# A change to a kernel

A Trainium2 kernel in raw Bass. Each change is traced through the code before it is run; then its result is given, and at the end why.

## The inputs

From the reference program:

~~~python
kernel_name = 'mk_early_fusion_d1_tok_img1024_r4_79979d'
~~~

The reference program's inputs, by name, type and shape:

~~~text
x: float32 [16, 3, 96, 96]
txt: float32 [16, 77, 256]
L0_tok_W: float32 [768, 256]
L0_tok_b: float32 [256]
L0_tok_cls_token: float32 [1, 1, 256]
L0_tok_pos_embedding: float32 [1, 37, 256]
L0_tok_gamma: float32 [256]
L0_tok_beta: float32 [256]
L0_attn_W_dq: float32 [128, 256]
L0_attn_W_uq: float32 [256, 128]
L0_attn_W_dkv: float32 [128, 256]
L0_attn_W_uk: float32 [256, 128]
L0_attn_W_uv: float32 [256, 128]
L0_attn_W_o: float32 [256, 256]
L0_ffn_w_gate: float32 [1024, 256]
L0_ffn_w_up: float32 [1024, 256]
L0_ffn_w_down: float32 [256, 1024]
~~~

## The kernel

This version passes the check below. Parts that the changes do not touch are left out, as marked.

~~~python
from contextlib import ExitStack
import concourse.bass as bass
from concourse import mybir
F32 = mybir.dt.float32
BF16 = mybir.dt.bfloat16
ALU = mybir.AluOpType
ACT = mybir.ActivationFunctionType
AX_X = mybir.AxisListType.X
P = 128
BATCH = 16
PAIRS = BATCH // 2
PATCH = 16
# ... lines 13 to 16 left out
T = IMG + TXT
E = 256
EK = E // P
PK = 3 * PATCH * PATCH // P
B_AT = 64
ROWS = B_AT + IMG
# ... lines 23 to 29 stand in the diff
EPS = 1e-5
TINY = 1e-5
# ... lines 32 to 39 stand in the diff
        def psum(name, shape):
            return ctx.enter_context(nc.psum_tensor(name, shape, F32))
        def sem(name):
# ... lines 43 to 50 stand in the diff
        gam = sb("gam", [P, E])
# ... lines 52 to 65 stand in the diff
        wg = sb("wg", [P, EK, INNER], BF16)
        wu = sb("wu", [P, EK, INNER], BF16)
        wd = sb("wd", [P, IK, E], BF16)
        ones = sb("ones", [P, P])
        eps_t = sb("eps_t", [P, 2])
        w_abs = sb("w_abs", [P, 4])
        w_mean = sb("w_mean", [P, 4])
# ... lines 73 to 85 left out
        a_ve = sb("a_ve", [P, 2])
# ... lines 87 to 99 stand in the diff
        f_mv = sb("f_mv", [P, 2])
        f_ve = sb("f_ve", [P, 1])
        f_rs = sb("f_rs", [P, 1])
        fx = sb("fx", [P, E])
        fq = sb("fq", [P, E])
        fqb = sb("fqb", [P, E], BF16)
        fxT = sb("fxT", [P, EK, T], BF16)
        xs = sb("xs", [P, 8])
        hs = sb("hs", [P, 8])
        th = sb("th", [P, 2, HALF])
        ga = sb("ga", [P, 2, HALF])
        hid = sb("hid", [P, INNER])
        hq = sb("hq", [P, INNER])
# ... lines 113 to 119 stand in the diff
        M1 = psum("M1", [P, 512])
# ... lines 121 to 126 stand in the diff
        ld_row = sem("ld_row")
        ld_attn = sem("ld_attn")
# ... lines 129 to 133 left out
        set_pool = sem("set_pool")
        zero_rows = sem("zero_rows")
        wq_ps = sem("wq_ps")
# ... lines 137 to 142 stand in the diff
        wstep = sem("wstep")
# ... lines 144 to 156 left out
        s_ars = sem("s_ars")
# ... lines 158 to 175 stand in the diff
        s_rsum = sem("s_rsum")
# ... lines 177 to 188 left out
        s_gu_ps = sem("s_gu_ps")
        s_th = sem("s_th")
        s_ga = sem("s_ga")
        s_hid = sem("s_hid")
# ... lines 193 to 195 left out
        s_hT_ps = sem("s_hT_ps")
# ... lines 197 to 203 stand in the diff
        block = ctx.enter_context(nc.Block())
        @block.sync
        def _(sp):
            sp.dma_start(pat[:], patches[0]).then_inc(ld_pat, 16)
            sp.dma_start(w_emb[:], tok_w.rearrange("(k p) e -> p k e", p=P)).then_inc(ld_tok, 16)
# ... lines 209 to 215 stand in the diff
            sp.dma_start(wg_f[:].rearrange("p (k e) -> p k e", k=EK),
                         w_gateT.rearrange("(k p) e -> p k e", p=P)).then_inc(ld_ffn, 16)
            sp.dma_start(wu_f[:].rearrange("p (k e) -> p k e", k=EK),
                         w_upT.rearrange("(k p) e -> p k e", p=P)).then_inc(ld_ffn, 16)
            sp.dma_start(wd_f[:].rearrange("p (k e) -> p k e", k=IK),
                         w_downT.rearrange("(k p) e -> p k e", p=P)).then_inc(ld_ffn, 16)
            def load_patches(i):
                sp.wait_ge(s_emb_ps, i)
# ... lines 224 to 241 left out
            sp.wait_ge(stored, PAIRS * 64)
        @block.gpsimd
        def _(pool):
            pool.memset(tokbias[:], 0.0).then_inc(zero_rows, 1)
# ... lines 246 to 252 stand in the diff
            def embed(i):
                pool.wait_ge(s_emv, i + 1)
                pool.tensor_tensor(e_ve[0:ROWS], e_mv[0:ROWS, 1:2], eps_t[0:ROWS, 0:1], ALU.add).then_inc(s_eve, 1)
                pool.wait_ge(s_eve, i + 1)
                pool.tensor_tensor(e_rs[0:ROWS], e_ve[0:ROWS], nhalf[0:ROWS, 0:1], ALU.pow).then_inc(s_ers, 1)
            def ln1(i):
                pool.wait_ge(s_amv, i * 2 + 2)
# ... lines 260 to 265 stand in the diff
                pool.wait_ge(s_fve, i * 2 + x + 1)
# ... lines 267 to 290 stand in the diff
                act.dma_start(tokbias[at + 1:at + IMG],
                              tok_b.rearrange("(o e) -> o e", o=1).broadcast_to([NPATCH, E])).then_inc(ld_row, 16)
                act.dma_start(posrow[at:at + IMG], pos[0]).then_inc(ld_row, 16)
            act.dma_start(gam[:], gamma.rearrange("(o e) -> o e", o=1).broadcast_to([P, E])).then_inc(ld_tok, 16)
            act.dma_start(bet[:], beta.rearrange("(o e) -> o e", o=1).broadcast_to([P, E])).then_inc(ld_tok, 16)
            hp = h[:].rearrange("p (i x) e -> p i x e", x=2)
            tp = txt.rearrange("(i x) t e -> t i x e", x=2)
            act.dma_start(hp[IMG:T, :, 0], tp[:, :, 0]).then_inc(ld_txt, 16)
# ... lines 299 to 321 stand in the diff
                         M0[0:T].rearrange("p (x h d) -> p x h d", x=2, h=HEADS)).then_inc(s_v, 1)
            def exp(i, x):
                for n in range(2):
                    act.wait_ge(s_st_ps, (i * 2 + x) * 2 + n + 1)
                    if not (i is 0 and x == 0):
# ... lines 327 to 363 stand in the diff
            with act.Fori(1, PAIRS) as i:
                iteration(i)
            ffn(PAIRS - 1, 0)
            ffn(PAIRS - 1, 1)
        @block.vector
        def _(dve):
            dve.wait_ge(ld_row, N_ROW)
            dve.tensor_tensor(tokbias[0:ROWS], tokbias[0:ROWS], posrow[0:ROWS], ALU.add).then_inc(set_dve, 1)
            def embed_stats(i):
                dve.wait_ge(s_emb_ps, i + 1)
                dve.tensor_tensor(emb[0:ROWS], emb_ps[0:ROWS], tokbias[0:ROWS], ALU.add).then_inc(s_emb, 1)
                dve.wait_ge(ld_txt, N_TXT)
                dve.wait_ge(s_emb, i + 1)
                dve.bn_stats(e_st[0:ROWS], emb[0:ROWS]).then_inc(s_est, 1)
                dve.wait_ge(ld_txt, N_TXT)
                dve.wait_ge(s_est, i + 1)
                dve.bn_aggr(e_mv[0:ROWS], e_st[0:ROWS]).then_inc(s_emv, 1)
            def embed_norm(i):
                dve.wait_ge(s_ers, i + 1)
                dve.tensor_scalar(embn[0:ROWS], emb[0:ROWS], e_mv[0:ROWS, 0:1], e_rs[0:ROWS, 0:1],
                                  ALU.subtract, ALU.mult).then_inc(s_embn, 1)
                dve.wait_ge(s_embn, i + 1)
                dve.tensor_tensor(emb[0:ROWS], embn[0:ROWS], gam[0:ROWS], ALU.mult).then_inc(s_embg, 1)
                dve.wait_ge(s_embg, i + 1)
                for x, at in ((0, 0), (1, B_AT)):
                    dve.tensor_tensor(hrow(i, x, at, at + IMG), emb[at:at + IMG], bet[at:at + IMG],
                                      ALU.add).then_inc(s_h[x], 1)
            def ln1_stats(i):
# ... lines 392 to 395 left out
                for x in range(2):
                    dve.wait_ge(ld_txt, N_TXT)
                    dve.wait_ge(s_ast[x], i + 1)
                    dve.bn_aggr(a_mv[0:T, x], a_st[0:T, x]).then_inc(s_amv, 1)
            def ln1_norm(i):
                dve.wait_ge(s_ars, i + 1)
                if i is not 0:
                    dve.wait_ge(s_xnT_ps, i)
# ... lines 404 to 432 stand in the diff
                dve.wait_ge(s_rsum, i * 2 + x + 1)
                dve.tensor_tensor(y[0:T].rearrange("p (h d) -> p h d", h=HEADS), Y_ps[0:T, :, 0:HS],
                                  rsum[0:T].rearrange("p (h o) -> p h o", o=1).broadcast_to([T, HEADS, HS]),
                                  ALU.mult).then_inc(s_y, 1)
                dve.wait_ge(s_y, i * 2 + x + 1)
                dve.tensor_tensor(hrow(i, x), hrow(i, x), y[0:T], ALU.add).then_inc(s_h2, 1)
# ... lines 439 to 446 left out
            def ffn_in(i, x):
# ... lines 448 to 458 left out
                dve.tensor_scalar(xs[0:T, 3:4], xs[0:T, 1:2], xs[0:T, 1:2], w_fac[0:T, 1:2],
                                  ALU.mult, ALU.mult).then_inc(s_xs, 1)
                dve.wait_ge(s_xs, n * 6 + 3)
                dve.tensor_scalar(xs[0:T, 5:6], xs[0:T, 4:5], QMAX, None, ALU.mult).then_inc(s_xs, 1)
                dve.wait_ge(s_xs, n * 6 + 6)
                dve.tensor_scalar(fq[0:T], fx[0:T], xs[0:T, 5:6], MAGIC, ALU.mult, ALU.add).then_inc(s_fq, 1)
                dve.wait_ge(s_fq, n + 1)
                dve.tensor_scalar(fqb[0:T], fq[0:T], MAGIC, None, ALU.subtract).then_inc(s_fqb, 1)
# ... lines 467 to 481 stand in the diff
                dve.tensor_reduce(hs[0:T, 0:1], hid[0:T], AX_X, ALU.max, apply_absolute_value=True).then_inc(s_hs, 1)
                dve.wait_ge(s_hs, n * 5 + 1)
                dve.tensor_scalar(hs[0:T, 1:2], hs[0:T, 0:1], xs[0:T, 3:4], TINY, ALU.mult, ALU.max).then_inc(s_hs, 1)
# ... lines 485 to 487 left out
                dve.tensor_scalar(hs[0:T, 4:5], hs[0:T, 2:3], xs[0:T, 3:4], QMAX, ALU.mult, ALU.mult).then_inc(s_hs, 1)
                dve.tensor_scalar(hs[0:T, 5:6], hs[0:T, 1:2], w_fac[0:T, 2:3], None, ALU.mult).then_inc(s_hs, 1)
            def hidden_int(i, x):
                n = i * 2 + x
                dve.wait_ge(s_hq, n + 1)
                dve.tensor_scalar(hqb[0:T], hq[0:T], MAGIC, None, ALU.subtract).then_inc(s_hqb, 1)
            def ffn_out(i, x):
                n = i * 2 + x
                dve.wait_ge(s_d_ps, n + 1)
                dve.wait_ge(s_hs, n * 5 + 5)
                if i is not 0:
                    dve.wait_ge(stored, i * 64)
                dve.scalar_tensor_tensor(res[0:T, x], D_ps[0:T], hs[0:T, 5:6], hrow(i, x),
                                         ALU.mult, ALU.add).then_inc(s_res, 1)
            dve.wait_ge(set_dve, 1)
            dve.wait_ge(ld_tok, 3 * 16)
            embed_stats(0)
            embed_norm(0)
# ... lines 506 to 523 stand in the diff
                dve.tensor_scalar(w[:], w[:], w_inv[:, n:n + 1], MAGIC, ALU.mult, ALU.add).then_inc(wstep, 1)
                dve.wait_ge(wstep, 2 * n + 1)
                dve.tensor_scalar(flat, w[:], MAGIC, 1.0, ALU.subtract, ALU.min).then_inc(wstep, 1)
                dve.wait_ge(wstep, 2 * n + 2)
# ... lines 528 to 540 stand in the diff
            ln1_stats(1)
# ... lines 542 to 582 stand in the diff
            ffn(PAIRS - 1, 0)
            ln2_stats(PAIRS - 1, 1)
            ffn(PAIRS - 1, 1)
        @block.tensor
        def _(pe):
            def transpose_xn(i):
                pe.wait_ge(s_xn, i * 2 + 2)
                if i is not 0:
                    pe.wait_ge(s_y, i * 2)
                for x in range(2):
                    for k in range(EK):
# ... lines 594 to 671 stand in the diff
                pe.wait_ge(ld_pat, (i + 1) * 16)
                for k in range(PK):
                    mm = pe.matmul(emb_ps[0:ROWS], pat[:, k], w_emb[:, k], start=k == 0, stop=k == PK - 1)
                mm.then_inc(s_emb_ps, 1)
            def transpose_fx(i, x):
                n = i * 2 + x
                pe.wait_ge(s_fqb, n + 1)
                if not (i is 0 and x == 0):
                    pe.wait_ge(s_hT, n)
                for k in range(EK):
                    mm = pe.transpose(fT_ps[:, k * T:(k + 1) * T], fqb[0:T, k * P:(k + 1) * P], ident_h[0:T, 0:T])
                mm.then_inc(s_fxT_ps, 1)
            def gate_up(i, x, n):
# ... lines 685 to 691 left out
                for ps, w in ((G_ps, wg), (U_ps, wu)):
                    for k in range(EK):
                        mm = pe.matmul(ps[0:T], fxT[:, k], w[:, k, n * HALF:(n + 1) * HALF],
                                       start=k == 0, stop=k == EK - 1)
                mm.then_inc(s_gu_ps, 1)
            def transpose_hid(i, x):
                pe.wait_ge(s_hqb, i * 2 + x + 1)
                for k in range(IK):
                    mm = pe.transpose(fT_ps[:, k * T:(k + 1) * T], hqb[0:T, k * P:(k + 1) * P], ident_h[0:T, 0:T])
                mm.then_inc(s_hT_ps, 1)
            def down(i, x):
                pe.wait_ge(s_hT, i * 2 + x + 1)
# ... lines 704 to 776 stand in the diff
            for x in range(2):
                transpose_fx(PAIRS - 1, x)
                gate_up(PAIRS - 1, x, 0)
                gate_up(PAIRS - 1, x, 1)
                transpose_hid(PAIRS - 1, x)
                down(PAIRS - 1, x)
def kernel(x, txt, L0_tok_W, L0_tok_b, L0_tok_cls_token, L0_tok_pos_embedding, L0_tok_gamma, L0_tok_beta,
# ... lines 784 to 789 left out
    img = np.asarray(x).reshape(PAIRS, 2, 3, SIDE, PATCH, SIDE, PATCH).transpose(0, 1, 2, 4, 6, 3, 5)
    img = img.reshape(PAIRS, 2, PK, P, NPATCH).transpose(0, 3, 2, 1, 4)
    patches = np.zeros((PAIRS, P, PK, ROWS), img.dtype)
    patches[..., 1:IMG] = img[:, :, :, 0]
# ... lines 794 to 818 stand in the diff
    args = {k: nc.dram_tensor(k, v.shape, mybir.dt.from_np(v.dtype), kind="ExternalInput").ap()
            for k, v in arrays.items()}
    out = nc.dram_tensor("out", (BATCH, T, E), F32, kind="ExternalOutput").ap()
    fusion_kernel(nc, out=out, **args)
    r = run(nc, [arrays], core_ids=[0])
    return r.results[0]["out"]
~~~

## The check

Each version is built for the chip and then run in the instruction-level simulator with its race detector on. The run must end, and the outputs must be finite and agree with the reference within bounds. A version can fail by a data race, a semaphore race, a deadlock, NaN or inf, wrong values, a read of memory that it has not written, or a refusal by the build. The simulator fills memory that was never written with NaN and refuses most reads of bytes that still belong to an earlier tile.

## Change 1, to the kernel above

~~~diff
--- before.py
+++ after.py
@@ -23,7 +23,11 @@
 HEADS = 16
 HS = E // HEADS
 LAT = 128
-GROUPS = 4
+BANKS = 4
+HPB = HEADS // BANKS
+PARTS = 3
+COPIES = 8
+SHIFT = P - T
 INNER = 1024
 IK = INNER // P
 HALF = INNER // 2
@@ -32,8 +36,8 @@
 QMAX = 127.0
 MAGIC = 1.5 * 2.0 ** 23
 NEG = -1e30
-def fusion_kernel(nc, patches, txt, tok_w, tok_b, cls, pos, gamma, beta, w_dq, w_uqT, w_dkvT, w_uk,
-                  w_uv, w_oT, w_gateT, w_upT, w_downT, identity, masks, head_cols, out):
+def fusion_kernel(nc, patches, txt, tok_w, tok_b, cls, pos, gamma, beta, w_dq, w_uqT, w_dkv, w_uk,
+                  w_uv, w_oT, w_gateT, w_upT, w_downT, identity, masks, out):
     with ExitStack() as ctx:
         def sb(name, shape, dt=F32):
             return ctx.enter_context(nc.sbuf_tensor(name, shape, dt))
@@ -43,8 +47,9 @@
             return ctx.enter_context(nc.semaphore(name))
         ident = sb("ident", [P, P])
         ident_h = sb("ident_h", [P, P], BF16)
-        mask_sb = sb("mask_sb", [P, 4, T], BF16)
-        hcol = sb("hcol", [P, 8])
+        picks = sb("picks", [P, BANKS + 1, P], BF16)
+        mask_sb = sb("mask_sb", [P, 2, T], BF16)
+        maxmask = sb("maxmask", [P, 2, HPB, T], BF16)
         w_emb = sb("w_emb", [P, PK, E])
         tokbias = sb("tokbias", [P, E])
         posrow = sb("posrow", [P, E])
@@ -52,14 +57,13 @@
         bet = sb("bet", [P, E])
         dq_sb = sb("dq_sb", [P, E])
         uqT_sb = sb("uqT_sb", [P, E])
-        dkvT_sb = sb("dkvT_sb", [P, EK, LAT])
+        dkv_sb = sb("dkv_sb", [P, E])
         uk_sb = sb("uk_sb", [P, EK, LAT])
         uv_sb = sb("uv_sb", [P, EK, LAT])
         oT_sb = sb("oT_sb", [P, EK, E])
-        wq = sb("wq", [P, EK, E])
         wqT = sb("wqT", [P, EK, E])
-        k_eff = sb("k_eff", [P, E])
-        v_eff = sb("v_eff", [P, E])
+        kv_eff = sb("kv_eff", [P, 2 * E])
+        w_qkv = sb("w_qkv", [P, EK, 3 * E])
         wg_f = sb("wg_f", [P, EK * INNER])
         wu_f = sb("wu_f", [P, EK * INNER])
         wd_f = sb("wd_f", [P, IK * E])
@@ -87,13 +91,14 @@
         a_rs = sb("a_rs", [P, 2])
         xn = sb("xn", [P, 2, E])
         xnT = sb("xnT", [P, EK, 2 * T])
-        ckvT = sb("ckvT", [P, 2 * T])
-        qT = sb("qT", [P, 2, EK, 2 * T])
-        kT = sb("kT", [P, 2, EK, 2 * T])
+        stk = sb("stk", [P, 2, 2, HEADS, COPIES, HS], BF16)
+        rest = sb("rest", [P, 2, 2 * E])
+        stT = sb("stT", [P, 2, 2, 8 * T + SHIFT], BF16)
         vone = sb("vone", [P, 2, HEADS, HS + 1])
-        nmax = sb("nmax", [P, EK, 2 * P])
-        qm = sb("qm", [P, 2, EK, T])
-        prob = sb("prob", [P, GROUPS, 4, T])
+        nmax = sb("nmax", [P, HEADS])
+        nmax_r = sb("nmax_r", [P, HEADS])
+        nmax_p = sb("nmax_p", [P, HPB, BANKS, PARTS], BF16)
+        prob = sb("prob", [P, BANKS, 4, T])
         rsum = sb("rsum", [P, HEADS])
         y = sb("y", [P, E])
         f_st = sb("f_st", [P, 6])
@@ -113,7 +118,7 @@
         hqb = sb("hqb", [P, INNER], BF16)
         hT = sb("hT", [P, IK, T], BF16)
         res = sb("res", [P, 2, E])
-        S_ps = psum("S_ps", [P, GROUPS, 512])
+        S_ps = psum("S_ps", [P, BANKS, 512])
         G_ps = psum("G_ps", [P, 512])
         U_ps = psum("U_ps", [P, 512])
         M0 = psum("M0", [P, 512])
@@ -121,6 +126,8 @@
         fT_ps = G_ps[:, :].bitcast(BF16)
         D_ps = U_ps[:, 0:E]
         emb_ps = M1[:, 0:E]
+        St_ps = S_ps[:].rearrange("p j n -> p (j n)").bitcast(BF16).rearrange("p (j n) -> p j n", j=BANKS)
+        M1_h = M1[:, :].bitcast(BF16)
         Y_ps = M0[:, 0:HEADS * (HS + 1)].rearrange("p (h d) -> p h d", h=HEADS)
         ld_const = sem("ld_const")
         ld_tok = sem("ld_tok")
@@ -137,6 +144,8 @@
         wq_sb = sem("wq_sb")
         keff_ps = sem("keff_ps")
         keff_sb = sem("keff_sb")
+        wkv_ps = sem("wkv_ps")
+        wkv_sb = sem("wkv_sb")
         wabs = sem("wabs")
         wsum = sem("wsum")
         wscale = sem("wscale")
@@ -158,18 +167,20 @@
         s_xn = sem("s_xn")
         s_xnT_ps = sem("s_xnT_ps")
         s_xnT = sem("s_xnT")
-        s_q_ps = sem("s_q_ps")
-        s_ckv_ps = sem("s_ckv_ps")
-        s_ckv = sem("s_ckv")
-        s_q = sem("s_q")
-        s_k_ps = sem("s_k_ps")
-        s_k = sem("s_k")
+        s_qk_ps = sem("s_qk_ps")
+        s_parta = sem("s_parta")
+        s_rest = sem("s_rest")
+        s_partb = sem("s_partb")
+        s_partc = sem("s_partc")
+        s_stk_ps = sem("s_stk_ps")
+        s_stk = sem("s_stk")
         s_v_ps = sem("s_v_ps")
         s_v = sem("s_v")
         s_s_ps = sem("s_s_ps")
         s_nmax = sem("s_nmax")
         s_nmT_ps = sem("s_nmT_ps")
-        s_qm = sem("s_qm")
+        s_nmp = sem("s_nmp")
+        s_nmT = sem("s_nmT")
         s_st_ps = sem("s_st_ps")
         s_prob = sem("s_prob")
         s_y_ps = sem("s_y_ps")
@@ -197,7 +208,7 @@
         s_hT = sem("s_hT")
         s_d_ps = sem("s_d_ps")
         s_res = sem("s_res")
-        N_CONST, N_TOK, N_ROW, N_ATTN, N_FFN, N_TXT = 64, 16, 96, 96, 48, 48
+        N_CONST, N_TOK, N_ROW, N_ATTN, N_FFN, N_TXT = 80, 16, 96, 96, 48, 48
         ZERO_ROWS = 2
         def hrow(i, x, a=0, b=T):
             return h[a:b, bass.ds(i * 2 + x, 1), :].rearrange("p o e -> p (o e)")
@@ -209,7 +220,7 @@
             sp.dma_start(ident[:], identity).then_inc(ld_const, 16)
             sp.dma_start(dq_sb[:], w_dq).then_inc(ld_attn, 16)
             sp.dma_start(uqT_sb[:], w_uqT).then_inc(ld_attn, 16)
-            sp.dma_start(dkvT_sb[:], w_dkvT.rearrange("(k p) e -> p k e", p=P)).then_inc(ld_attn, 16)
+            sp.dma_start(dkv_sb[:], w_dkv).then_inc(ld_attn, 16)
             sp.dma_start(uk_sb[:], w_uk.rearrange("(k p) e -> p k e", p=P)).then_inc(ld_attn, 16)
             sp.dma_start(uv_sb[:], w_uv.rearrange("(k p) e -> p k e", p=P)).then_inc(ld_attn, 16)
             sp.dma_start(oT_sb[:], w_oT.rearrange("(k p) e -> p k e", p=P)).then_inc(ld_attn, 16)
@@ -246,7 +257,7 @@
             pool.memset(posrow[:], 0.0).then_inc(zero_rows, 1)
             pool.memset(nhalf[:], -0.5).then_inc(set_pool, 1)
             pool.memset(ones[:], 1.0).then_inc(set_pool, 1)
-            pool.memset(nmax[:], 0.0).then_inc(set_pool, 1)
+            pool.memset(stT[:], 0.0).then_inc(set_pool, 1)
             pool.memset(vone[:], 1.0).then_inc(set_pool, 1)
             pool.memset(eps_t[:], EPS).then_inc(set_pool, 1)
             pool.wait_ge(set_pool, 5)
@@ -260,6 +271,16 @@
                 pool.tensor_tensor(a_ve[0:T], a_mv[0:T, :, 1], eps_t[0:T], ALU.add).then_inc(s_ave, 1)
                 pool.wait_ge(s_ave, i + 1)
                 pool.tensor_tensor(a_rs[0:T], a_ve[0:T], nhalf[0:T], ALU.pow).then_inc(s_ars, 1)
+            def part_c(i, x):
+                n = i * 2 + x
+                pool.wait_ge(s_partb, n * 2 + 2)
+                r = rest[0:T, x].rearrange("p (s h o d) -> p s h o d", s=2, h=HEADS, o=1)
+                pool.tensor_tensor(stk[0:T, x, 0, :, 6:8], r[:, 0].broadcast_to([T, HEADS, 2, HS]),
+                                   stk[0:T, x, 0, :, 3:4].broadcast_to([T, HEADS, 2, HS]),
+                                   ALU.subtract).then_inc(s_partc, 1)
+                pool.tensor_tensor(stk[0:T, x, 1, :, 2:6:3], r[:, 1].broadcast_to([T, HEADS, 2, HS]),
+                                   stk[0:T, x, 1, :, 1:2].broadcast_to([T, HEADS, 2, HS]),
+                                   ALU.subtract).then_inc(s_partc, 1)
             def ln2(i, x):
                 pool.wait_ge(s_fmv, i * 2 + x + 1)
                 pool.tensor_tensor(f_ve[0:T], f_mv[0:T, 1:2], eps_t[0:T, 0:1], ALU.add).then_inc(s_fve, 1)
@@ -267,24 +288,32 @@
                 pool.tensor_tensor(f_rs[0:T], f_ve[0:T], nhalf[0:T, 0:1], ALU.pow).then_inc(s_frs, 1)
             def iteration(i):
                 ln2(i - 1, 0)
+                part_c(i, 0)
+                part_c(i, 1)
+                ln2(i - 1, 1)
                 embed(i + 1)
-                ln2(i - 1, 1)
                 ln1(i + 1)
             embed(0)
             ln1(0)
+            part_c(0, 0)
+            part_c(0, 1)
             embed(1)
             ln1(1)
             with pool.Fori(1, PAIRS - 1) as i:
                 iteration(i)
             ln2(PAIRS - 2, 0)
+            part_c(PAIRS - 1, 0)
+            part_c(PAIRS - 1, 1)
             ln2(PAIRS - 2, 1)
             ln2(PAIRS - 1, 0)
             ln2(PAIRS - 1, 1)
         @block.scalar
         def _(act):
             act.dma_start(ident_h[:], masks[:, 0:P]).then_inc(ld_const, 16)
-            act.dma_start(mask_sb[:], masks[:, P:P + 4 * T].rearrange("p (m t) -> p m t", m=4)).then_inc(ld_const, 16)
-            act.dma_start(hcol[:], head_cols).then_inc(ld_const, 16)
+            act.dma_start(picks[:], masks[:, P:P * (BANKS + 2)].rearrange("p (m t) -> p m t", t=P)).then_inc(ld_const, 16)
+            m = masks[:, P * (BANKS + 2):].rearrange("p (x m t) -> p x m t", x=2, t=T)
+            act.dma_start(mask_sb[:], m[:, :, 0]).then_inc(ld_const, 16)
+            act.dma_start(maxmask[:], m[:, :, 1:]).then_inc(ld_const, 16)
             act.wait_ge(zero_rows, ZERO_ROWS)
             for at in (0, B_AT):
                 act.dma_start(tokbias[at:at + 1], cls[0]).then_inc(ld_row, 16)
@@ -299,23 +328,36 @@
             act.dma_start(hp[0:B_AT, :, 1], tp[0:B_AT, :, 1]).then_inc(ld_txt, 16)
             act.dma_start(hp[ROWS:T, :, 1], tp[B_AT:TXT, :, 1]).then_inc(ld_txt, 16)
             act.wait_ge(wq_ps, 1)
-            act.copy(wq[:].rearrange("p k e -> p (k e)"), M0[:]).then_inc(wq_sb, 1)
-            act.copy(wqT[:].rearrange("p k e -> p (k e)"), M1[:]).then_inc(wq_sb, 1)
+            act.activation(w_qkv[:, :, 0:E], G_ps[:].rearrange("p (k e) -> p k e", k=EK), ACT.Copy,
+                           scale=HS ** -0.5).then_inc(wq_sb, 1)
+            act.copy(wqT[:].rearrange("p k e -> p (k e)"), U_ps[:]).then_inc(wq_sb, 1)
             act.wait_ge(keff_ps, 1)
-            act.copy(k_eff[:], M0[:, 0:E]).then_inc(keff_sb, 1)
-            act.copy(v_eff[:], M0[:, E:2 * E]).then_inc(keff_sb, 1)
+            act.copy(kv_eff[:], G_ps[:]).then_inc(keff_sb, 1)
+            act.wait_ge(wkv_ps, 1)
+            act.copy(w_qkv[:, 0, E:3 * E], U_ps[:]).then_inc(wkv_sb, 1)
+            act.wait_ge(wkv_ps, 2)
+            act.copy(w_qkv[:, 1, E:3 * E], G_ps[:]).then_inc(wkv_sb, 1)
             def evac_xnT(i):
                 act.wait_ge(s_xnT_ps, i + 1)
                 act.copy(xnT[:].rearrange("p k t -> p (k t)"), M0[:, 0:EK * 2 * T]).then_inc(s_xnT, 1)
-            def evac_ckv_q(i):
-                act.wait_ge(s_ckv_ps, i + 1)
-                act.copy(ckvT[:], M0[:, 0:2 * T]).then_inc(s_ckv, 1)
-                act.wait_ge(s_q_ps, i + 1)
-                if i is not 0:
-                    act.wait_ge(s_st_ps, (i * 2) * 2)
-                for odd in range(2):
-                    act.activation(qT[:, odd].rearrange("p k t -> p (k t)"), M1[:, 0:EK * 2 * T], ACT.Copy,
-                                   scale=hcol[:, odd:odd + 1]).then_inc(s_q, 1)
+            def part_a(i, x):
+                act.wait_ge(s_qk_ps, i * 2 + x + 1)
+                q = M1[0:T].rearrange("p (s h o d) -> p s h o d", s=2, h=HEADS, o=1)
+                act.copy(stk[0:T, x, 0, :, 0:3], q[:, 0].broadcast_to([T, HEADS, 3, HS])).then_inc(s_parta, 1)
+                act.copy(stk[0:T, x, 1, :, 0:7:3], q[:, 1].broadcast_to([T, HEADS, 3, HS])).then_inc(s_parta, 1)
+            def part_b(i, x):
+                act.wait_ge(s_rest, i * 2 + x + 1)
+                r = rest[0:T, x].rearrange("p (s h o d) -> p s h o d", s=2, h=HEADS, o=1)
+                act.copy(stk[0:T, x, 0, :, 3:6], r[:, 0].broadcast_to([T, HEADS, 3, HS])).then_inc(s_partb, 1)
+                act.copy(stk[0:T, x, 1, :, 1:8:3], r[:, 1].broadcast_to([T, HEADS, 3, HS])).then_inc(s_partb, 1)
+            def evac_stack(i, x):
+                for n in range(4):
+                    act.wait_ge(s_stk_ps, (i * 2 + x) * 4 + n + 1)
+                    act.copy(stT[:, n % 2, n // 2, 0:8 * T], St_ps[:, n, 0:8 * T]).then_inc(s_stk, 1)
+            def evac_max(i, x):
+                act.wait_ge(s_nmT_ps, i * 2 + x + 1)
+                act.copy(maxmask[0:BANKS * PARTS, x].rearrange("p c t -> p (c t)"),
+                         M1_h[0:BANKS * PARTS, 0:HPB * T]).then_inc(s_nmT, 1)
             def evac_v(i):
                 act.wait_ge(s_v_ps, i + 1)
                 act.copy(vone[0:T, :, :, 0:HS],
@@ -327,37 +369,50 @@
                         act.wait_ge(s_y_ps, i * 2 + x)
                     act.activation(prob[0:T, 2 * n:2 * n + 2].rearrange("p g c t -> p g (c t)"),
                                    S_ps[0:T, 2 * n:2 * n + 2, 0:4 * T], ACT.Exp).then_inc(s_prob, 1)
-            def tanh(i, x):
-                for n in range(2):
-                    c = (i * 2 + x) * 2 + n
-                    act.wait_ge(s_gu_ps, c + 1)
-                    act.activation(th[0:T, n], G_ps[0:T], ACT.Tanh, scale=xs[0:T, 2:3]).then_inc(s_th, 1)
+            def tanh(i, x, n):
+                act.wait_ge(s_gu_ps, (i * 2 + x) * 2 + n + 1)
+                act.activation(th[0:T, n], G_ps[0:T], ACT.Tanh, scale=xs[0:T, 2:3]).then_inc(s_th, 1)
             def evac_hT(i, x):
                 act.wait_ge(s_hT_ps, i * 2 + x + 1)
                 act.copy(hT[:].rearrange("p k t -> p (k t)"), fT_ps[:, 0:IK * T]).then_inc(s_hT, 1)
             def quant(i, x):
                 act.wait_ge(s_hs, (i * 2 + x) * 5 + 4)
                 act.activation(hq[0:T], hid[0:T], ACT.Copy, scale=hs[0:T, 4:5], bias=MAGIC).then_inc(s_hq, 1)
-            def attn_front(i):
-                evac_xnT(i)
-                evac_ckv_q(i)
-                evac_v(i)
-            attn_front(0)
+            evac_xnT(0)
+            part_a(0, 0)
+            evac_v(0)
+            part_b(0, 0)
+            part_a(0, 1)
+            part_b(0, 1)
+            evac_stack(0, 0)
+            evac_max(0, 0)
             exp(0, 0)
+            evac_stack(0, 1)
+            evac_max(0, 1)
             exp(0, 1)
             def ffn(i, x):
-                tanh(i, x)
+                tanh(i, x, 0)
+                tanh(i, x, 1)
                 quant(i, x)
                 evac_hT(i, x)
             def iteration(i):
                 evac_xnT(i)
-                evac_ckv_q(i)
-                tanh(i - 1, 0)
+                part_a(i, 0)
                 evac_v(i)
+                part_b(i, 0)
+                part_a(i, 1)
+                tanh(i - 1, 0, 0)
+                part_b(i, 1)
+                tanh(i - 1, 0, 1)
+                evac_stack(i, 0)
+                quant(i - 1, 0)
+                evac_max(i, 0)
                 exp(i, 0)
-                quant(i - 1, 0)
                 evac_hT(i - 1, 0)
-                tanh(i - 1, 1)
+                evac_stack(i, 1)
+                tanh(i - 1, 1, 0)
+                evac_max(i, 1)
+                tanh(i - 1, 1, 1)
                 exp(i, 1)
                 quant(i - 1, 1)
                 evac_hT(i - 1, 1)
@@ -404,29 +459,31 @@
                 for x in range(2):
                     dve.tensor_scalar(xn[0:T, x], hrow(i, x), a_mv[0:T, x, 0:1], a_rs[0:T, x:x + 1],
                                       ALU.subtract, ALU.mult).then_inc(s_xn, 1)
-            def evac_k(i):
-                dve.wait_ge(s_k_ps, i + 1)
-                for odd in range(2):
-                    dve.tensor_scalar(kT[:, odd].rearrange("p k t -> p (k t)"), M1[:, 0:EK * 2 * T],
-                                      hcol[:, 2 + odd:3 + odd], hcol[:, 4 + odd:5 + odd],
-                                      ALU.mult, ALU.add).then_inc(s_k, 1)
+            def take_rest(i, x):
+                n = i * 2 + x
+                dve.wait_ge(s_parta, n * 2 + 2)
+                dve.tensor_tensor(rest[0:T, x].rearrange("p (s h d) -> p s h d", s=2, h=HEADS),
+                                  M1[0:T].rearrange("p (s h d) -> p s h d", s=2, h=HEADS),
+                                  stk[0:T, x, :, :, 0], ALU.subtract).then_inc(s_rest, 1)
             def row_max(i, x):
-                for j in range(GROUPS):
+                for j in range(BANKS):
                     dve.wait_ge(s_s_ps, (i * 2 + x) * 4 + j + 1)
-                    if j == 0 and not (i is 0 and x == 0):
-                        dve.wait_ge(s_nmT_ps, i * 2 + x)
-                    c = 32 * j + HS
-                    dve.tensor_reduce(nmax[0:T, :, c:c + P - HS + 1:P - HS],
-                                      S_ps[0:T, j, 0:4 * T].rearrange("p (b o k) -> p b o k", b=2, o=2),
+                    dve.tensor_reduce(nmax[0:T, j * HPB:(j + 1) * HPB],
+                                      S_ps[0:T, j, 0:HPB * T].rearrange("p (c k) -> p c k", c=HPB),
                                       AX_X, ALU.max, negate=True).then_inc(s_nmax, 1)
-            def add_max(i, x):
-                dve.wait_ge(s_nmT_ps, i * 2 + x + 1)
-                if not (i is 0 and x == 0):
-                    dve.wait_ge(s_st_ps, (i * 2 + x) * 2)
-                for odd in range(2):
-                    dve.tensor_tensor(qm[:, odd],
-                                      M1[:, 0:4 * T].rearrange("p (b o t) -> p b o t", b=2, o=2)[:, :, odd],
-                                      qT[:, odd, :, x * T:(x + 1) * T], ALU.add).then_inc(s_qm, 1)
+            def split_max(i, x):
+                n = i * 2 + x
+                dve.wait_ge(s_nmax, n * 4 + 4)
+                whole = nmax[0:T].rearrange("p (j c) -> p j c", j=BANKS)
+                left = nmax_r[0:T].rearrange("p (j c) -> p j c", j=BANKS)
+                a, b, c = (nmax_p[0:T, :, :, k].rearrange("p c j -> p j c") for k in range(PARTS))
+                dve.tensor_copy(a, whole).then_inc(s_nmp, 1)
+                dve.wait_ge(s_nmp, n * 4 + 1)
+                dve.tensor_tensor(left, whole, a, ALU.subtract).then_inc(s_nmp, 1)
+                dve.wait_ge(s_nmp, n * 4 + 2)
+                dve.tensor_copy(b, left).then_inc(s_nmp, 1)
+                dve.wait_ge(s_nmp, n * 4 + 3)
+                dve.tensor_tensor(c, left, b, ALU.subtract).then_inc(s_nmp, 1)
             def attn_out(i, x):
                 dve.wait_ge(s_y_ps, i * 2 + x + 1)
                 dve.reciprocal(rsum[0:T], Y_ps[0:T, :, HS]).then_inc(s_rsum, 1)
@@ -467,15 +524,13 @@
             def evac_fxT(i, x):
                 dve.wait_ge(s_fxT_ps, i * 2 + x + 1)
                 dve.tensor_copy(fxT[:].rearrange("p k t -> p (k t)"), fT_ps[:, 0:EK * T]).then_inc(s_fxT, 1)
-            def gate_up(i, x):
-                for n in range(2):
-                    c = (i * 2 + x) * 2 + n
-                    dve.wait_ge(s_th, c + 1)
-                    dve.scalar_tensor_tensor(ga[0:T, n], th[0:T, n], 1.0, G_ps[0:T], ALU.add, ALU.mult)\
-                        .then_inc(s_ga, 1)
-                    dve.wait_ge(s_ga, c + 1)
-                    dve.tensor_tensor(hid[0:T, n * HALF:(n + 1) * HALF], ga[0:T, n], U_ps[0:T],
-                                      ALU.mult).then_inc(s_hid, 1)
+            def gate_up(i, x, n):
+                c = (i * 2 + x) * 2 + n
+                dve.wait_ge(s_th, c + 1)
+                dve.scalar_tensor_tensor(ga[0:T, n], th[0:T, n], 1.0, G_ps[0:T], ALU.add, ALU.mult).then_inc(s_ga, 1)
+                dve.wait_ge(s_ga, c + 1)
+                dve.tensor_tensor(hid[0:T, n * HALF:(n + 1) * HALF], ga[0:T, n], U_ps[0:T],
+                                  ALU.mult).then_inc(s_hid, 1)
             def hidden_scale(i, x):
                 n = i * 2 + x
                 dve.wait_ge(s_hid, n * 2 + 2)
@@ -506,18 +561,19 @@
             dve.wait_ge(ld_txt, N_TXT)
             ln1_stats(0)
             ln1_norm(0)
+            take_rest(0, 0)
+            take_rest(0, 1)
             dve.wait_ge(ld_ffn, N_FFN)
             for n, w in enumerate((wg_f, wu_f, wd_f)):
                 dve.tensor_reduce(w_abs[:, n:n + 1], w[:], AX_X, ALU.add, apply_absolute_value=True).then_inc(wabs, 1)
             dve.wait_ge(wsum, 1)
-            dve.tensor_scalar(w_mean[:, 0:3], M0[:, 0:3], 1.0 / (E * INNER), TINY, ALU.mult, ALU.max).then_inc(wscale, 1)
+            dve.tensor_scalar(w_mean[:, 0:3], U_ps[:, 0:3], 1.0 / (E * INNER), TINY, ALU.mult, ALU.max).then_inc(wscale, 1)
             dve.wait_ge(wscale, 1)
             dve.reciprocal(w_inv[:, 0:3], w_mean[:, 0:3]).then_inc(wscale, 1)
             dve.tensor_scalar(w_fac[:, 0:1], w_mean[:, 0:1], 0.5 / QMAX, None, ALU.mult).then_inc(wscale, 1)
             dve.tensor_scalar(w_fac[:, 1:2], w_mean[:, 0:1], w_mean[:, 1:2], 0.5 / QMAX / QMAX,
                               ALU.mult, ALU.mult).then_inc(wscale, 1)
             dve.tensor_scalar(w_fac[:, 2:3], w_mean[:, 2:3], 1.0 / QMAX, None, ALU.mult).then_inc(wscale, 1)
-            evac_k(0)
             def ternary(n, w, wt):
                 flat = wt[:].rearrange("p k e -> p (k e)")
                 dve.wait_ge(wscale, 5)
@@ -528,13 +584,13 @@
                 dve.tensor_scalar(flat, flat, -1.0, None, ALU.max).then_inc(wternary, 1)
             ternary(0, wg_f, wg)
             row_max(0, 0)
-            add_max(0, 0)
+            split_max(0, 0)
             embed_stats(1)
             ternary(1, wu_f, wu)
             embed_norm(1)
             row_max(0, 1)
             attn_out(0, 0)
-            add_max(0, 1)
+            split_max(0, 1)
             ternary(2, wd_f, wd)
             attn_out(0, 1)
             ln2_stats(0, 0)
@@ -542,41 +598,45 @@
             ln1_norm(1)
             def iteration(i, last=False):
                 ffn_in(i - 1, 0)
+                take_rest(i, 0)
                 evac_fxT(i - 1, 0)
+                take_rest(i, 1)
                 ln2_stats(i - 1, 1)
-                gate_up(i - 1, 0)
-                evac_k(i)
+                gate_up(i - 1, 0, 0)
+                gate_up(i - 1, 0, 1)
                 row_max(i, 0)
-                add_max(i, 0)
-                if not last:
-                    embed_stats(i + 1)
+                split_max(i, 0)
                 hidden_scale(i - 1, 0)
                 ffn_in(i - 1, 1)
                 hidden_int(i - 1, 0)
                 if not last:
-                    embed_norm(i + 1)
+                    embed_stats(i + 1)
                 evac_fxT(i - 1, 1)
                 ffn_out(i - 1, 0)
+                if not last:
+                    embed_norm(i + 1)
                 row_max(i, 1)
+                split_max(i, 1)
+                gate_up(i - 1, 1, 0)
                 attn_out(i, 0)
-                add_max(i, 1)
-                gate_up(i - 1, 1)
+                gate_up(i - 1, 1, 1)
                 hidden_scale(i - 1, 1)
-                attn_out(i, 1)
-                hidden_int(i - 1, 1)
                 ln2_stats(i, 0)
                 if not last:
                     ln1_stats(i + 1)
-                ffn_out(i - 1, 1)
+                hidden_int(i - 1, 1)
                 if not last:
                     ln1_norm(i + 1)
+                attn_out(i, 1)
+                ffn_out(i - 1, 1)
             with dve.Fori(1, PAIRS - 1) as i:
                 iteration(i)
             iteration(PAIRS - 1, last=True)
             def ffn(i, x):
                 ffn_in(i, x)
                 evac_fxT(i, x)
-                gate_up(i, x)
+                gate_up(i, x, 0)
+                gate_up(i, x, 1)
                 hidden_scale(i, x)
                 hidden_int(i, x)
                 ffn_out(i, x)
@@ -594,78 +654,72 @@
                         mm = pe.transpose(M0[:, (k * 2 + x) * T:(k * 2 + x + 1) * T],
                                           xn[0:T, x, k * P:(k + 1) * P], ident[0:T, 0:T])
                 mm.then_inc(s_xnT_ps, 1)
-            def project_ckv_q(i):
-                pe.wait_ge(s_xnT, i + 1)
+            def project_qk(i, x):
+                if x == 0:
+                    pe.wait_ge(s_xnT, i + 1)
+                    if i is not 0:
+                        pe.wait_ge(s_nmT, i * 2)
+                else:
+                    pe.wait_ge(s_rest, i * 2 + 1)
                 for k in range(EK):
-                    mm = pe.matmul(M0[:, 0:2 * T], dkvT_sb[:, k], xnT[:, k], start=k == 0, stop=k == EK - 1)
-                mm.then_inc(s_ckv_ps, 1)
-                if i is not 0:
-                    pe.wait_ge(s_qm, i * 4)
-                for o in range(EK):
+                    mm = pe.matmul(M1[0:T], xnT[:, k, x * T:(x + 1) * T], w_qkv[:, k, 0:2 * E],
+                                   start=k == 0, stop=k == EK - 1)
+                mm.then_inc(s_qk_ps, 1)
+            def project_v(i):
+                for x in range(2):
                     for k in range(EK):
-                        mm = pe.matmul(M1[:, o * 2 * T:(o + 1) * 2 * T], wq[:, k, o * P:(o + 1) * P], xnT[:, k],
-                                       start=k == 0, stop=k == EK - 1)
-                mm.then_inc(s_q_ps, 1)
-            def project_v(i):
-                pe.wait_ge(s_ckv, i + 1)
-                for x in range(2):
-                    mm = pe.matmul(M0[0:T, x * E:(x + 1) * E], ckvT[:, x * T:(x + 1) * T], v_eff[:],
-                                   start=True, stop=True)
+                        mm = pe.matmul(M0[0:T, x * E:(x + 1) * E], xnT[:, k, x * T:(x + 1) * T],
+                                       w_qkv[:, k, 2 * E:3 * E], start=k == 0, stop=k == EK - 1)
                 mm.then_inc(s_v_ps, 1)
-            def project_k(i):
-                pe.wait_ge(s_q, i * 2 + 2)
-                for o in range(EK):
-                    mm = pe.matmul(M1[:, o * 2 * T:(o + 1) * 2 * T], k_eff[:, o * P:(o + 1) * P], ckvT[:],
-                                   start=True, stop=True)
-                mm.then_inc(s_k_ps, 1)
+            def stack(i, x):
+                n = i * 2 + x
+                pe.wait_ge(s_partc, n * 2 + 2)
+                for m in range(4):
+                    if m % 2 == 0 and not (i is 0 and x == 0):
+                        pe.wait_ge(s_prob, n * 2 - 1 + m // 2)
+                    for hd in range(8):
+                        mm = pe.transpose(St_ps[:, m, hd * T:(hd + 1) * T],
+                                          stk[0:T, x, m % 2, m // 2 * 8 + hd].rearrange("p g d -> p (g d)"),
+                                          ident_h[0:T, 0:T])
+                    mm.then_inc(s_stk_ps, 1)
             def scores(i, x):
-                if not (i is 0 and x == 0):
-                    pe.wait_ge(s_prob, (i * 2 + x) * 2)
-                for j in range(GROUPS):
-                    pe.matmul(S_ps[0:T, j, 0:4 * T], ident_h[0:T, 0:T],
-                              mask_sb[0:T, 2 * x:2 * x + 1].broadcast_to([T, 4, T]), start=True, stop=False)
-                pe.wait_ge(s_k, i * 2 + 2)
-                for b in range(EK):
-                    for odd in range(2):
-                        c = b * 2 + odd
-                        for j in range(GROUPS):
-                            mm = pe.matmul(S_ps[0:T, j, c * T:(c + 1) * T],
-                                           qT[32 * j:32 * j + 32, odd, b, x * T:(x + 1) * T],
-                                           kT[32 * j:32 * j + 32, odd, b, x * T:(x + 1) * T],
-                                           start=False, stop=c == 3)
-                            if c == 3:
-                                mm.then_inc(s_s_ps, 1)
+                for j in range(BANKS):
+                    if j % 2 == 0:
+                        pe.wait_ge(s_stk, (i * 2 + x) * 4 + j + 2)
+                    pe.matmul(S_ps[:, j, 0:HPB * T], picks[:, BANKS],
+                              mask_sb[:, x:x + 1].broadcast_to([P, HPB, T]), start=True, stop=False)
+                    for c in range(HPB):
+                        at = (j % 2 * HPB + c) * T
+                        mm = pe.matmul(S_ps[:, j, c * T:(c + 1) * T], stT[:, 0, j // 2, at:at + P], stT[:, 1, j // 2, at:at + T],
+                                       start=False, stop=c == HPB - 1)
+                    mm.then_inc(s_s_ps, 1)
+            def scores_T(i, x):
+                for j in range(BANKS):
+                    pe.wait_ge(s_nmax, (i * 2 + x) * 4 + j + 1)
+                    for c in range(HPB):
+                        at = (j % 2 * HPB + c) * T
+                        pe.matmul(S_ps[:, j, c * T:(c + 1) * T], stT[:, 1, j // 2, at:at + P], stT[:, 0, j // 2, at:at + T],
+                                  start=c == 0, stop=False)
             def transpose_max(i, x):
-                pe.wait_ge(s_nmax, (i * 2 + x) * 4 + 4)
-                if i is 0 and x == 0:
-                    pe.wait_ge(s_k, 2)
-                for c in range(4):
-                    mm = pe.transpose(M1[:, c * T:(c + 1) * T], nmax[0:T, c // 2, (c % 2) * P:(c % 2 + 1) * P],
-                                      ident[0:T, 0:T])
+                pe.wait_ge(s_nmp, (i * 2 + x) * 4 + 4)
+                for c in range(HPB):
+                    mm = pe.transpose(M1_h[0:BANKS * PARTS, c * T:(c + 1) * T],
+                                      nmax_p[0:T, c].rearrange("p j k -> p (j k)"), ident_h[0:T, 0:T])
                 mm.then_inc(s_nmT_ps, 1)
-            def scores_T(i, x):
-                for j in range(GROUPS):
-                    pe.matmul(S_ps[0:T, j, 0:4 * T], ident_h[0:T, 0:T],
-                              mask_sb[0:T, 2 * x + 1:2 * x + 2].broadcast_to([T, 4, T]), start=True, stop=False)
-                pe.wait_ge(s_qm, (i * 2 + x) * 2 + 2)
-                for b in range(EK):
-                    for odd in range(2):
-                        c = b * 2 + odd
-                        for j in range(GROUPS):
-                            mm = pe.matmul(S_ps[0:T, j, c * T:(c + 1) * T],
-                                           kT[32 * j:32 * j + 32, odd, b, x * T:(x + 1) * T],
-                                           qm[32 * j:32 * j + 32, odd, b, :],
-                                           start=False, stop=c == 3)
-                            if c == 3 and j % 2:
-                                mm.then_inc(s_st_ps, 1)
+            def add_max_mask(i, x):
+                pe.wait_ge(s_nmT, i * 2 + x + 1)
+                for j in range(BANKS):
+                    mm = pe.matmul(S_ps[:, j, 0:HPB * T], picks[:, j],
+                                   maxmask[:, x].rearrange("p c t -> p (c t)"), start=False, stop=True)
+                    if j % 2:
+                        mm.then_inc(s_st_ps, 1)
             def values(i, x):
                 pe.wait_ge(s_prob, (i * 2 + x) * 2 + 2)
                 pe.wait_ge(s_v, i + 1)
                 if x == 1:
                     pe.wait_ge(s_y, i * 2 + 1)
                 for hd in range(HEADS):
-                    b, j, odd = hd // 8, hd % 8 // 2, hd % 2
-                    mm = pe.matmul(Y_ps[0:T, hd], prob[0:T, j, b * 2 + odd], vone[0:T, x, hd],
+                    mm = pe.matmul(Y_ps[0:T, hd], prob[0:T, hd // HPB, hd % HPB], vone[0:T, x, hd],
                                    start=True, stop=True)
                 mm.then_inc(s_y_ps, 1)
             def embed(i):
@@ -704,73 +758,82 @@
                 for k in range(IK):
                     mm = pe.matmul(D_ps[0:T], hT[:, k], wd[:, k], start=k == 0, stop=k == IK - 1)
                 mm.then_inc(s_d_ps, 1)
+            pe.wait_ge(ld_tok, 3 * 16)
+            embed(0)
             pe.wait_ge(ld_const, N_CONST)
             pe.wait_ge(ld_attn, N_ATTN)
             for o in range(EK):
-                pe.matmul(M0[:, o * E:(o + 1) * E], dq_sb[:, o * P:(o + 1) * P], uqT_sb[:], start=True, stop=True)
+                pe.matmul(G_ps[:, o * E:(o + 1) * E], dq_sb[:, o * P:(o + 1) * P], uqT_sb[:], start=True, stop=True)
             for o in range(EK):
-                mm = pe.matmul(M1[:, o * E:(o + 1) * E], uqT_sb[:, o * P:(o + 1) * P], dq_sb[:], start=True, stop=True)
+                mm = pe.matmul(U_ps[:, o * E:(o + 1) * E], uqT_sb[:, o * P:(o + 1) * P], dq_sb[:], start=True, stop=True)
             mm.then_inc(wq_ps, 1)
             pe.wait_ge(wq_sb, 2)
             for k in range(EK):
-                pe.matmul(M0[:, 0:E], uk_sb[:, k], wqT[:, k], start=k == 0, stop=k == EK - 1)
+                pe.matmul(G_ps[:, 0:E], uk_sb[:, k], wqT[:, k], start=k == 0, stop=k == EK - 1)
             for k in range(EK):
-                mm = pe.matmul(M0[:, E:2 * E], uv_sb[:, k], oT_sb[:, k], start=k == 0, stop=k == EK - 1)
+                mm = pe.matmul(G_ps[:, E:2 * E], uv_sb[:, k], oT_sb[:, k], start=k == 0, stop=k == EK - 1)
             mm.then_inc(keff_ps, 1)
-            pe.wait_ge(ld_tok, 3 * 16)
-            embed(0)
-            pe.wait_ge(keff_sb, 2)
+            pe.wait_ge(keff_sb, 1)
+            for k, ps in enumerate((U_ps, G_ps)):
+                pe.matmul(ps[:], dkv_sb[:, k * P:(k + 1) * P], kv_eff[:], start=True, stop=True).then_inc(wkv_ps, 1)
             pe.wait_ge(set_pool, 5)
             transpose_xn(0)
             pe.wait_ge(s_emb, 1)
-            project_ckv_q(0)
+            pe.wait_ge(wkv_sb, 2)
+            project_qk(0, 0)
             project_v(0)
-            project_k(0)
+            project_qk(0, 1)
+            stack(0, 0)
             pe.wait_ge(wabs, 3)
-            pe.wait_ge(s_v, 1)
-            pe.matmul(M0[:, 0:3], ones[:], w_abs[:, 0:3], start=True, stop=True).then_inc(wsum, 1)
+            pe.matmul(U_ps[:, 0:3], ones[:], w_abs[:, 0:3], start=True, stop=True).then_inc(wsum, 1)
             scores(0, 0)
+            scores_T(0, 0)
+            pe.wait_ge(s_rest, 2)
             transpose_max(0, 0)
-            scores_T(0, 0)
-            pe.wait_ge(s_qm, 2)
+            add_max_mask(0, 0)
             embed(1)
-            pe.wait_ge(wscale, 1)
+            stack(0, 1)
             values(0, 0)
             scores(0, 1)
+            scores_T(0, 1)
             pe.wait_ge(s_emb, 2)
             transpose_max(0, 1)
-            scores_T(0, 1)
+            add_max_mask(0, 1)
             values(0, 1)
             pe.wait_ge(wternary, 3)
             def iteration(i, last=False):
+                transpose_xn(i)
                 transpose_fx(i - 1, 0)
-                transpose_xn(i)
-                project_ckv_q(i)
+                project_qk(i, 0)
+                project_v(i)
                 gate_up(i - 1, 0, 0)
-                project_v(i)
-                project_k(i)
+                project_qk(i, 1)
                 gate_up(i - 1, 0, 1)
+                stack(i, 0)
                 scores(i, 0)
-                pe.wait_ge(s_k, i * 2 + 2)
+                scores_T(i, 0)
+                pe.wait_ge(s_rest, i * 2 + 2)
                 transpose_max(i, 0)
-                scores_T(i, 0)
-                if not last:
-                    pe.wait_ge(s_qm, i * 4 + 2)
-                    embed(i + 1)
+                add_max_mask(i, 0)
                 transpose_hid(i - 1, 0)
                 down(i - 1, 0)
+                if not last:
+                    pe.wait_ge(s_nmT, i * 2 + 1)
+                    embed(i + 1)
+                transpose_fx(i - 1, 1)
+                stack(i, 1)
+                gate_up(i - 1, 1, 0)
+                scores(i, 1)
                 values(i, 0)
-                transpose_fx(i - 1, 1)
-                scores(i, 1)
-                gate_up(i - 1, 1, 0)
+                scores_T(i, 1)
                 if not last:
                     pe.wait_ge(s_emb, i + 2)
                 transpose_max(i, 1)
-                scores_T(i, 1)
                 gate_up(i - 1, 1, 1)
-                values(i, 1)
+                add_max_mask(i, 1)
                 transpose_hid(i - 1, 1)
                 down(i - 1, 1)
+                values(i, 1)
             with pe.Fori(1, PAIRS - 1) as i:
                 iteration(i)
             iteration(PAIRS - 1, last=True)
@@ -794,25 +857,23 @@
     patches[..., B_AT + 1:ROWS] = img[:, :, :, 1]
     order = np.arange(T)
     order_b = np.concatenate([order[IMG:IMG + B_AT], order[0:IMG], order[ROWS:T]])
-    masks = np.zeros((P, P + 4 * T), ml_dtypes.bfloat16)
+    masks = np.zeros((P, P * (BANKS + 2) + 2 * (1 + HPB) * T), ml_dtypes.bfloat16)
     masks[:, 0:P] = np.eye(P)
+    for j in range(BANKS + 1):
+        masks[SHIFT:P, P * (j + 1):P * (j + 1) + T] = np.eye(T)
+        if j < BANKS:
+            masks[j * PARTS:(j + 1) * PARTS, P * (j + 1):P * (j + 1) + T] = 1.0
     for n, o in enumerate((order, order_b)):
+        at = P * (BANKS + 2) + n * (1 + HPB) * T
         m = np.where(o[None, :] > o[:, None], NEG, 0.0)
-        masks[0:T, P + 2 * n * T:P + (2 * n + 1) * T] = m
-        masks[0:T, P + (2 * n + 1) * T:P + (2 * n + 2) * T] = m.T
-    row = np.arange(P)
-    head_cols = np.zeros((P, 8), np.float32)
-    for odd in range(2):
-        own = row // HS % 2 == odd
-        head_cols[:, odd] = own * HS ** -0.5
-        head_cols[:, 2 + odd] = own
-        head_cols[:, 4 + odd] = row % 32 == (HS if odd == 0 else 0)
+        masks[SHIFT:P, at:at + T] = m
+        masks[SHIFT:P, at + T:at + (1 + HPB) * T] = np.tile(m.T, (1, HPB))
     arrays = {
         "patches": patches, "txt": txt, "tok_w": L0_tok_W, "tok_b": L0_tok_b, "cls": L0_tok_cls_token,
         "pos": L0_tok_pos_embedding, "gamma": L0_tok_gamma, "beta": L0_tok_beta, "w_dq": L0_attn_W_dq,
-        "w_uqT": L0_attn_W_uq.T, "w_dkvT": L0_attn_W_dkv.T, "w_uk": L0_attn_W_uk, "w_uv": L0_attn_W_uv,
+        "w_uqT": L0_attn_W_uq.T, "w_dkv": L0_attn_W_dkv, "w_uk": L0_attn_W_uk, "w_uv": L0_attn_W_uv,
         "w_oT": L0_attn_W_o.T, "w_gateT": L0_ffn_w_gate.T, "w_upT": L0_ffn_w_up.T, "w_downT": L0_ffn_w_down.T,
-        "identity": np.eye(P, dtype=np.float32), "masks": masks, "head_cols": head_cols,
+        "identity": np.eye(P, dtype=np.float32), "masks": masks,
     }
     arrays = {k: np.ascontiguousarray(v) for k, v in arrays.items()}
     nc = bacc.Bacc("TRN2", target_bir_lowering=False, num_devices=1)
~~~

### Trace

1. The diff, in order.
- Constants: GROUPS becomes BANKS=4, with HPB=4, PARTS=3, COPIES=8, SHIFT=P-T.
- Arguments: w_dkvT becomes w_dkv; head_cols goes.
- SBUF: picks, maxmask, dkv_sb, kv_eff, w_qkv, stk, rest, stT, nmax_r, nmax_p arrive; dkvT_sb, wq, k_eff, v_eff, qT, kT, ckvT, qm, hcol go.
- PSUM views: St_ps is bf16 over S_ps, M1_h is bf16 over M1.
- Semaphores: wkv_*, s_qk_ps, s_part*, s_rest, s_stk*, s_nmp, s_nmT. N_CONST is 80.
- Pool: stT memset, part_c, reordered loop.
- ACT: mask loads, weight evacuations, part_a, part_b, evac_stack, evac_max, split tanh.
- DVE: take_rest, row_max, split_max, reorder.
- PE: project_qk, project_v, stack, scores, scores_T, transpose_max, add_max_mask, setup in G_ps/U_ps.
- Host: masks layout.

2. Constant loads. ident, ident_h, picks, mask_sb and maxmask give 5×16=80, which equals N_CONST. set_pool still counts nhalf, ones, stT, vone, eps_t: five.

3. Weight setup. G_ps and U_ps take the two wq products; ACT reads both, and PE's `pe.wait_ge(wq_sb, 2)` precedes the rewrite of G_ps. `keff_sb, 1` precedes the wkv matmuls: k=0 to U_ps (wqT already read), k=1 to G_ps (kv_eff already read). `wkv_sb, 2` precedes project_qk, so w_qkv is whole. The U_ps[:,0:3] write for wsum follows that wait as well. dkv_sb is [LAT, E], so `dkv_sb[:, k*P:(k+1)*P]` as stationary gives E-chunk rows by 2E columns: correct. The removed waits on s_v and wscale guarded M0 around wsum; wsum now lives in U_ps, next written by gate_up after wternary 3, which follows wscale.

4. Does the split reproduce q·k? Query copies: 0:3=a, 3:6=b, 6:8=c. Key copies: 0,3,6=a; 1,4,7=b; 2,5=c. The products are aa, ab, ac, ba, bb, bc, ca, cb; only cc is dropped. take_rest forms M1 − copy 0, which is a for both s. part_c subtracts copy 3 (b) for q and copy 1 (b) for k. The broadcasts have three free dims each, and Pool's operands are all in SBUF.

5. Ordering of stk and rest. part_a waits s_qk_ps 2i+x+1; take_rest waits s_parta 2n+2; part_b waits s_rest n+1; part_c waits s_partb 2n+2; stack waits s_partc 2n+2. Overwrite for i+1: part_a follows s_qk_ps of i+1, issued after stack(i,1). The PSUM page of the Trainium skill says matmuls start and complete in program order, so stack's reads are over. part_c(i,1) finished before stack(i,1), so rest is free too.

6. M1 users. embed(0) writes, s_emb 1 closes it; project_qk(0,0); ACT then DVE read, s_rest 1; project_qk(0,1); s_rest 2; transpose_max(0,0); s_nmT 1 inside add_max_mask; embed(1); s_emb 2; transpose_max(0,1). For i=4: project_qk(4,0) waits s_nmT 8, that is evac_max(3,1); embed(5) waits s_nmT 9. In the last trip there is no embed, and transpose_max(7,1) follows add_max_mask(7,0), which waited s_nmT 15. Closed by these waits.

7. S_ps banks. stack m=0 waits s_prob 2n−1 (banks 0 and 1 read by exp), m=2 waits 2n. scores j=0 waits s_stk 4n+2: banks 0 and 1 evacuated, and half 0 of stT filled for q and k, since evac n writes `stT[:, n % 2, n // 2]`. j=2 waits 4n+4. scores_T on bank j waits s_nmax 4n+j+1, so row_max has left the bank. exp half n waits the s_st_ps increment at odd j. No two engines meet in a bank.

8. Written bits. Could scores_T with `start=c == 0` lose heads? Head 0 clears the whole bank on all four quadrants (128 output columns, from `at:at + P`) and sets only its T columns; heads 1 to 3 find clear bits and overwrite; add_max_mask then adds over 4T set columns. The PSUM page states exactly this zero region. In scores, the mask matmul covers 4T columns with start, then heads add.

9. stT edge. The last head starts at 7T, so the read ends at 7T+128 = 8T+SHIFT, the declared width. The tail is zero by memset; other heads read into the next head's written columns. Rows T to 127 of the outputs are finite and unused.

10. Mask arithmetic. picks[:, BANKS] has eye at rows SHIFT:P, and mask rows stand there too: out row m gets m's mask. picks[:, j] also selects rows 3j to 3j+2, where evac_max puts the three parts of bank j, column c·T+t. `"p (j k)"` gives row 3j+k: agrees. Rows 12 to SHIFT−1 are host zeros. This needs SHIFT ≥ 12; T's defining lines are left out. Every causal row keeps its diagonal, so the max is finite.

11. split_max: each step waits s_nmp 4n+1, +2, +3 on the preceding write, so DVE read-after-write is guarded. nmax_p is rewritten only after s_nmax of the next n, behind PE's earlier transpose_max. maxmask is rewritten after s_nmT_ps, behind the earlier add_max_mask.

12. Head order: bank j, slot c is head (j//2)·8+(j%2)·4+c = 4j+c; values uses hd // HPB, hd % HPB. Agrees. M0: transpose_xn waits s_y 2i, project_v follows s_xnT, values follow s_v.

13. Cycle search, trip i. PE's transpose_fx(i-1,0) needs ffn_in, first on DVE. take_rest(i,1) needs part_a(i,1), whose project_qk follows gate_up(i-1,0,0); that needs evac_fxT, placed before take_rest(i,1). ACT tanh(…,0,1) needs DVE's first gate_up, which needs only the earlier tanh. stack(i,0) needs Pool after ln2(i-1,0). ACT quant waits hidden_scale, after split_max(i,0), which needs only evac_stack(i,0), earlier on ACT. embed_stats(i+1) needs down(i-1,0), hence hidden_int and evac_hT, both earlier. gate_up(i-1,1,0) needs evac_fxT and ffn_out, both before row_max(i,1). attn_out(i,1) needs values(i,1) after down(i-1,1), needing hidden_int(i-1,1), earlier on DVE. ln2_stats(i,0) rewrites f_mv after ffn_in(i-1,1). No cycle. The last trip follows the same order.

14. Transposes into bf16 PSUM start at hd·T. With T even each pair fills an aligned word. T's value is in left-out lines, so this stays unverified.

15. Space: stk adds 16 KiB per partition, stT, rest and w_qkv a few KiB each, less the removed qT, kT, qm and nmax; visible tensors stay far below about 208 KiB.

16. Nothing found fails on the printed lines. The riskiest new access is scores overwriting S_ps after its use as transpose scratch, closed by `pe.wait_ge(s_stk, (i * 2 + x) * 4 + j + 2)`. Residual risk lies in the left-out gate_up waits and T. The forecast is a pass.

Verdict before the run: it passes the check (chance of passing: 82 in 100).

### Result

The version passed the check.

## Why change 1 passed

A near version failed with a data race:

~~~text
RaceCondition: Single-core race (core 0)
READ(stT) without proper synchronization with prior op WRITE(stT) which is Activation instruction #33, but this READ is only synchronized with Activation instructions through #32.
Prior Instruction I-291 : ACT TensorCopy wait:S[s_stk_ps]>=3 out=[dt.bfloat16@stT_set+912:[[3676, 128], [1, 912]]] in=[dt.bfloat16@S_ps_set+2048:[[4096, 128], [1, 912]]]  update:S[s_stk]++1
[cut]
~~~

From that version to this one:

~~~diff
--- before.py
+++ after.py
@@ -94,5 +94,5 @@
         stk = sb("stk", [P, 2, 2, HEADS, COPIES, HS], BF16)
         rest = sb("rest", [P, 2, 2 * E])
-        stT = sb("stT", [P, 2, HEADS * T + SHIFT], BF16)
+        stT = sb("stT", [P, 2, 2, 8 * T + SHIFT], BF16)
         vone = sb("vone", [P, 2, HEADS, HS + 1])
         nmax = sb("nmax", [P, HEADS])
@@ -354,6 +354,5 @@
                 for n in range(4):
                     act.wait_ge(s_stk_ps, (i * 2 + x) * 4 + n + 1)
-                    at = n // 2 * 8 * T
-                    act.copy(stT[:, n % 2, at:at + 8 * T], St_ps[:, n, 0:8 * T]).then_inc(s_stk, 1)
+                    act.copy(stT[:, n % 2, n // 2, 0:8 * T], St_ps[:, n, 0:8 * T]).then_inc(s_stk, 1)
             def evac_max(i, x):
                 act.wait_ge(s_nmT_ps, i * 2 + x + 1)
@@ -691,6 +690,6 @@
                               mask_sb[:, x:x + 1].broadcast_to([P, HPB, T]), start=True, stop=False)
                     for c in range(HPB):
-                        at = (j * HPB + c) * T
-                        mm = pe.matmul(S_ps[:, j, c * T:(c + 1) * T], stT[:, 0, at:at + P], stT[:, 1, at:at + T],
+                        at = (j % 2 * HPB + c) * T
+                        mm = pe.matmul(S_ps[:, j, c * T:(c + 1) * T], stT[:, 0, j // 2, at:at + P], stT[:, 1, j // 2, at:at + T],
                                        start=False, stop=c == HPB - 1)
                     mm.then_inc(s_s_ps, 1)
@@ -699,7 +698,7 @@
                     pe.wait_ge(s_nmax, (i * 2 + x) * 4 + j + 1)
                     for c in range(HPB):
-                        at = (j * HPB + c) * T
-                        pe.matmul(S_ps[:, j, c * T:(c + 1) * T], stT[:, 1, at:at + P], stT[:, 0, at:at + T],
-                                  start=True, stop=False)
+                        at = (j % 2 * HPB + c) * T
+                        pe.matmul(S_ps[:, j, c * T:(c + 1) * T], stT[:, 1, j // 2, at:at + P], stT[:, 0, j // 2, at:at + T],
+                                  start=c == 0, stop=False)
             def transpose_max(i, x):
                 pe.wait_ge(s_nmp, (i * 2 + x) * 4 + 4)
~~~

The most fragile point is a read wider than its head. `scores` takes `stT[:, 0, j // 2, at:at + P]`, 128 columns, while a head owns T. The message's 912 equals 8T, so T is 114 and SHIFT 14.

In the near version heads lay in one run. Bank j=1, c=3 starts at 7·114=798 and ends at 926, 14 columns past 912. Those columns belong to `evac_stack` n=2. For banks 0 and 1, `pe.wait_ge(s_stk, (i * 2 + x) * 4 + j + 2)` at j=0 proves only n=0 and n=1. The message fits: I-291 waits `s_stk_ps`>=3, writes `stT_set+912`, and is Activation #33, while the read is synchronized through #32. It does not name the read, but of the reads of `stT` only this matmul reaches column 912 before j=2 waits for the third and fourth evacuations.

The passing version declares `stT = sb("stT", [P, 2, 2, 8 * T + SHIFT], BF16)`. Each half ends at 926, and its last 14 columns come only from `pool.memset(stT[:], 0.0)`, which PE covers with `pe.wait_ge(set_pool, 5)`. The rule, from the message: a read needs proper synchronization with the prior writes of every byte it spans, even where the extra output rows are unused.

The same edit changes `start=True` to `start=c == 0` in `scores_T`. By the PSUM page the old form would clear earlier heads' bits, so the max addition would overwrite them; the near version had this form, but its message reports only the race.

On a chip. No chip run of this version is shown, and a pass in the simulator leaves that open.

The trace in hindsight. The forecast was right. Step 9 decided it: "8T+SHIFT, the declared width", with a zero tail, together with step 7's half-by-half `s_stk` count. Step 9 omits the `set_pool` wait that orders the memset before PE. Step 8 also closes the accumulation change correctly.

Step 15 is false in "the removed qT, kT, qm and nmax": `nmax` stays, shrunk from 2048 to 64 bytes per partition.

Steps 10 and 14 left T open; the near message gives 114, so T is even and SHIFT 14 is at least 12. Step 13 rested partly on left-out `gate_up` waits; the pass shows no deadlock in the simulator.

To carry over. When a matmul operand is read wider than the data it owns, check that the wait before it covers the writer of the extra columns too, especially where a buffer is filled in halves and consumed after the first half.
